# A change to a kernel

A Trainium2 kernel in raw Bass. Each change is traced through the code before it is run; then its result is given, and at the end why.

## The inputs

From the reference program:

~~~python
kernel_name = 'mk_adj_ffn_d2_adj_r2_13e86f'
~~~

The reference program's inputs, by name, type and shape:

~~~text
x: float32 [128, 128, 128]
adj: int32 [128, 128]
L0_gnn_W: float32 [128, 128]
L0_gnn_a: float32 [256, 1]
L0_ffn_gamma: float32 [128]
L0_ffn_beta: float32 [128]
L0_ffn_Wr: float32 [128, 8]
L0_ffn_br: float32 [8]
L0_ffn_W1: float32 [8, 128, 256]
L0_ffn_b1: float32 [8, 256]
L0_ffn_W2: float32 [8, 256, 128]
L0_ffn_b2: float32 [8, 128]
L1_gnn_W: float32 [128, 128]
L1_gnn_a: float32 [256, 1]
L1_ffn_router_w: float32 [32, 128]
L1_ffn_router_b: float32 [32]
L1_ffn_W1: float32 [32, 128, 32]
L1_ffn_b1: float32 [32, 32]
L1_ffn_W2: float32 [32, 32, 128]
L1_ffn_b2: float32 [32, 128]
~~~

## The kernel

This version passes the check below. Parts that the changes do not touch are left out, as marked.

~~~python
from contextlib import ExitStack
import concourse.bass as bass
from concourse import mybir
F32 = mybir.dt.float32
BF16 = mybir.dt.bfloat16
I32 = mybir.dt.int32
U32 = mybir.dt.uint32
ALU = mybir.AluOpType
ACT = mybir.ActivationFunctionType
AX = mybir.AxisListType
P = 128
NGRAPH = 128
G = 4
T = G * P
NG = NGRAPH // G
NTOK = NGRAPH * P
E0, H0 = 8, 256
E1, H1 = 32, 32
EPS = 1e-5
SLOPE = (0.2, 0.01)
# ... lines 21 to 38 stand in the diff
NX, NS, ND = 7, 10, 4
APART = 6
def first_of_two(n):
    return 0 if n % NS < (n - APART) % NS else 1
BATCH = [[(2 * b, 2) for b in range(NG // 2)] for l in range(2)]
ORDER = [(l * NG + g, k) for l in range(2) for g, k in BATCH[l]]
# ... lines 45 to 53 left out
RB = 4 * G
LOGITS = (T - G * E0, T - G * E1)
def program(nc, x, adj, W_0, a_0, gamma, beta, Wr, br, W1_0, b1_0, W2_0, b2_0,
            W_1, a_1, rw, rb, W1_1, b1_1, W2_1, b2_1, out):
    with ExitStack() as ctx:
        def sb(name, shape, dt=F32):
            return ctx.enter_context(nc.sbuf_tensor(name, shape, dt))
        sems = {}
        def sem(name):
            if name not in sems:
                sems[name] = ctx.enter_context(nc.semaphore(name))
            return sems[name]
        def after(eng, name, n, per=1, k=None):
            if n >= 0:
                eng.wait_ge(sem(name), per * n + (per if k is None else k))
        bank = [ctx.enter_context(nc.psum_tensor(f"bank{i}", [P, T], F32)) for i in range(8)]
        TP, XP, HB, SM = bank[0], bank[1], bank[4], bank[7]
# ... lines 71 to 102 left out
        cl = [sb("cl0", [P, E0]), sb("cl1", [P, E1])]
        brrow = sb("brrow", [P, E0])
        rw_row = sb("rw_row", [E1, P])
        rwT = sb("rwT", [P, E1])
# ... lines 107 to 113 stand in the diff
        iota = sb("iota", [P, E1 + 1])
        tcoli = sb("tcoli", [P, 2], I32)
        tcol = sb("tcol", [P, 2])
        regi = sb("regi", [P, E1 // 2], I32)
        regf = sb("regf", [P, E1 // 2])
        first = [sb(f"first{l}", [P, NB[l] // 2, 2]) for l in range(2)]
# ... lines 120 to 124 left out
        xT = sb("xT", [P, T])
        x1T = sb("x1T", [P, T])
# ... lines 127 to 145 left out
        staged = sb("staged", [P, NS, G, ROW + 1])
        stag = [staged[:, s, :, :] for s in range(NS)]
# ... lines 148 to 151 left out
        ma = sb("ma", [P, RB])
        mb = sb("mb", [P, RB])
        k1 = sb("k1", [P, RB])
        k2 = sb("k2", [P, RB])
        sd = sb("sd", [P, RB])
# ... lines 157 to 162 stand in the diff
        posoh = sb("posoh", [P, RB * NB[0]])
        dst = [sb(f"dst{s}", [P, RB], U32) for s in range(ND)]
        cnt = sb("cnt", [P, E1])
        cnti = sb("cnti", [P, E1], I32)
        ntsh = sb("ntsh", [P, E1], I32)
        cum = [sb(f"cum{s}", [P, 2 * E1]) for s in range(2)]
        ge = sb("ge", [P, 2, E1])
        gc = sb("gc", [P, 2, E1])
        bk = sb("bk", [P, 2])
        start = sb("start", [P, 2])
        off = sb("off", [P, 2])
        ohb = sb("ohb", [P, 2, E1])
        rb_ = sb("rb_", [P, E1])
        rbs = sb("rbs", [P, 2])
        sgs = sb("sgs", [P, 2])
        ta = sb("ta", [P, 2])
        tb = sb("tb", [P, 2])
        tc = sb("tc", [P, 2])
# ... lines 181 to 189 stand in the diff
            adj_i = raw("adj_i", [P, P], I32)
            adj_f = raw("adj_f", [P, P])
            arow = raw("arow", [P, 2, 2, P])
            wprod = raw("wprod", [P, 2, 2, P])
# ... lines 194 to 196 left out
            v1raw = raw("v1raw", [P, E1 * H1])
        NXI, NW, NO = 20, 6, 14
        with ExitStack() as first_mixture:
            def fm(name, shape):
                return first_mixture.enter_context(nc.sbuf_tensor(name, shape, F32))
# ... lines 202 to 209 left out
            st2 = [fm(f"st2_{s}", [P, 6]) for s in range(2)]
            mv2 = [fm(f"mv2_{s}", [P, 2, 2]) for s in range(2)]
            ve2 = fm("ve2", [P, 2])
# ... lines 213 to 225 stand in the diff
                skip_runtime_bounds_check_because="the table is made from counts of rows")[1]
        def column(engine, l, k, t, top):
            n = min(8, NTILE[l] - t)
            return numbers(engine, tab[l][2 * k + t // P:2 * k + t // P + 1, t % P:t % P + n], top)
# ... lines 230 to 232 left out
        vflat = vt[:, :, :].rearrange("p e c -> p (e c)")
# ... lines 234 to 237 left out
        def _(sp):
            def const(name, dst_, src):
                sp.dma_start(dst_, src).then_inc(sem(name), 16)
            def load(n):
# ... lines 242 to 256 stand in the diff
            for l, a in enumerate((a_0, a_1)):
                const("graph_in", arow[:, l, :, :], a.rearrange("(o k f) u -> o k (f u)", o=1, k=2).broadcast_to([P, 2, P]))
            const("adj_in", adj_i[:, :], adj)
            load(1)
            const("route_in", gcol[:, :], gamma.rearrange("(p u) -> p u", u=1))
            const("route_in", bcol[:, :], beta.rearrange("(p u) -> p u", u=1))
            const("route_in", wr_sb[:, :], Wr)
            const("route_in", brrow[:, :], br.rearrange("(u e) -> u e", u=1).broadcast_to([P, E0]))
            const("route_in", rw_row[:, :], rw)
            const("route_in", cl[1][:, :], rb.rearrange("(u e) -> u e", u=1).broadcast_to([P, E1]))
            const("w1_in", w1raw[:, :].rearrange("p (e h) -> p e h", e=E0), W1_0.rearrange("e d h -> d e h"))
            const("w1_in", b1row[:, :], b1_0.rearrange("e (c p) -> (e c) p", c=2))
            for n in range(2, NX):
                load(n)
            for c in range(2):
                const("w2_in", w2s[:, c * E0 * P:(c + 1) * E0 * P].rearrange("p (e d) -> p e d", e=E0),
                      W2_0[:, c * P:(c + 1) * P, :].rearrange("e p d -> p e d"))
# ... lines 274 to 282 stand in the diff
            pairs = [(a, b) for a in range(E0) for b in range(a + 1, E0)]
            for n in range(NX, NG):
                load(n)
                if n == NX + 1:
                    sp.wait_ge(sem("w1c"), 1)
                    sp.wait_ge(sem("spare"), 4)
                for k in range(max(2 * (n - NX - 1), 0), min(2 * (n - NX - 1) + 2, len(pairs))):
# ... lines 290 to 296 stand in the diff
            for t in range(NTILE[0]):
                if t >= NXI:
                    sp.wait_ge(*rows_out(t - NXI))
                if t % 8 == 0:
                    row = column(mybir.EngineType.SP, 0, 0, t, DUMMY[0])
                    wrow = column(mybir.EngineType.SP, 0, 1, t, (NB[0] - 1) * P)
                sp.dma_start(xi[t % NXI][:, :], xs0[bass.ds(row[t % 8], P), :]).then_inc(sem(f"tile_in{t % NXI}"), 16)
                after(sp, "gelu", t - NW)
                sp.dma_start(wt[t % NW][:, :], wpd[bass.ds(wrow[t % 8], P), :]).then_inc(sem(f"wt_in{t % NW}"), 16)
            for t in range(NTILE[0] - 15, NTILE[0], 2):
# ... lines 307 to 313 stand in the diff
                j, q = divmod(t, 4)
                if q == 0 and j >= NXQ:
                    sp.wait_ge(sem(f"stored{(j - NXQ) % NOQ}"), 16 * G * ((j - NXQ) // NOQ + 1))
                if t % 8 == 0:
                    row = column(mybir.EngineType.SP, 1, 0, t, DUMMY[1])
                sp.dma_start(xq[j % NXQ][:, q, :], xs1[bass.ds(row[t % 8], P), :]).then_inc(sem(f"tile_in{j % NXQ}"), 16)
            for s in range(NOQ):
                uses = sum(1 for j in range(QUADS) if j % NOQ == s)
                sp.wait_ge(sem(f"stored{s}"), 16 * G * uses)
        @block.gpsimd
        def _(pool):
            pool.memset(ident[:, :], 0.0).then_inc(sem("zeroed"), 1)
            pool.wait_ge(sem("zeroed"), 1)
            pool.affine_select(out=ident[:, :], in_=ident[:, :], compare_op=ALU.not_equal, fill=1.0, base=0,
                               pattern=[[-1, P]], channel_multiplier=1).then_inc(sem("ident"), 1)
# ... lines 329 to 333 left out
            def spreads(l, i):
# ... lines 335 to 340 left out
                if leaves:
                    m = n - 5
                    s = m % NS
                    if m >= NS:
                        pool.wait_ge(sem(f"scattered{s}"), 16 * G * (m // NS))
# ... lines 346 to 349 left out
                pool.tensor_tensor(ve[:, own], v, e, ALU.add).then_inc(sem("var_eps"), 1)
                after(pool, "var_eps", n + 1)
                if enters and leaves:
# ... lines 353 to 356 left out
                    to = bass.AP(tensor=lower.tensor, offset=lower.offset,
                                 ap=[list(whole), [half[0] + column_[1] - column_[0], 2], list(row)])
                    pool.tensor_tensor(to, ve[:, :].rearrange("p (h g) -> p h g", h=2),
                                       neghalf[:, :].rearrange("p (h g) -> p h g", h=2), ALU.pow).then_inc(sem("rstd"), 1)
                else:
                    to = stag[(n + 1) % NS][:, :, RA] if enters else stag[s][:, :, RS]
                    pool.tensor_tensor(to, ve[:, own], neghalf[:, own], ALU.pow).then_inc(sem("rstd"), 1)
                if leaves:
                    pool.iota(stag[s][:, :, ID].bitcast(I32), pattern=[[P, G]], base=T * (i - 5),
                              channel_multiplier=1).then_inc(sem("ids"), 1)
# ... lines 367 to 369 left out
                pool.memset(powers[:, e:e + 1], 2.0 ** (E0 - 1 - e))
            for k, (a, b) in enumerate((a, b) for a in range(E0) for b in range(a + 1, E0)):
                pool.memset(codes[:, k:k + 1], 2.0 ** (E0 - 1 - a) + 2.0 ** (E0 - 1 - b))
# ... lines 373 to 378 stand in the diff
            pool.wait_ge(sem("onesb"), 1)
            pool.affine_select(out=below[:, :], in_=onesb[:, :], compare_op=ALU.is_gt, fill=0.0, base=0,
                               pattern=[[1, P]], channel_multiplier=-1)
            pool.wait_ge(sem("pad"), 1)
            pool.memset(pad[:, ID:ID + 1].bitcast(I32), NOWHERE).then_inc(sem("pad"), 1)
            pool.memset(vt[:, :, :], 0.0).then_inc(sem("vt_zero"), 1)
            def scatter(n, half):
                l, g = divmod(n, NG)
                s, b = n % NS, OF_GROUP[n]
                after(pool, "dst", b)
                after(pool, "ids", n)
                for q in (2 * half, 2 * half + 1):
                    c = (n - ORDER[b][0]) * G + q
                    pool.indirect_dma_start(out=xs[l], out_offset=bass.IndirectOffsetOnAxis(ap=dst[b % ND][:, c:c + 1], axis=0),
                                            in_=stag[s][:, q, 0:ROW], in_offset=None).then_inc(sem(f"scattered{s}"), 16)
            def graph_layer(l):
# ... lines 395 to 400 left out
                for i in range(max(leave) + 1):
                    if (0, 5)[l] <= i < NG + 5:
                        spreads(l, i)
                    if l == 0 and i == 3:
                        pool.wait_ge(sem("b2_in"), 16)
                        pool.tensor_scalar(b2s[:, :], b2raw[:, :], -1.0, None, ALU.add).then_inc(sem("b2_less"), 1)
# ... lines 407 to 417 left out
            for j in range(len(TWOS) + 1):
                if j < len(TWOS):
# ... lines 420 to 422 left out
                    pool.tensor_tensor(ve2[:, 0:k], mv2[j % 2][:, 0:k, 1], eps[:, 0, 0:k], ALU.add).then_inc(sem("x2_ve"), 1)
# ... lines 424 to 431 left out
            for j in range(QUADS):
                after(pool, "oq", j)
                for q in range(4):
                    pool.indirect_dma_start(out=orow, out_offset=bass.IndirectOffsetOnAxis(
                        ap=xq[j % NXQ][:, q, ID:ID + 1].bitcast(U32), axis=0),
                        in_=oq[j % NOQ][:, q, :], in_offset=None, bounds_check=NTOK - 1,
                        oob_is_err=False).then_inc(sem(f"stored{j % NOQ}"), 16)
        @block.vector
        def _(dve):
            links = [0]
            def link(op):
                op.then_inc(sem("link"), 1)
                links[0] += 1
                dve.wait_ge(sem("link"), links[0])
            def settled():
                dve.wait_ge(sem("link"), links[0])
            def mark(op):
                op.then_inc(sem("link"), 1)
                links[0] += 1
                return op
# ... lines 452 to 463 left out
            def spread_parts(i):
# ... lines 465 to 474 left out
                def three():
                    settled()
                    after(dve, "var_eps", i)
                    dve.scalar_tensor_tensor(var[:, own], sm[:, own], 1.0 / P, qm[:, own], ALU.mult, ALU.add).then_inc(sem("moments"), 1)
# ... lines 479 to 494 left out
            dve.tensor_scalar(mask[1][:, :], adj_f[:, :], 0.0, MASKED, ALU.is_equal, ALU.mult).then_inc(sem("mask"), 1)
            dve.wait_ge(sem("wcat_ps"), 1)
            for l in range(2):
                o = l * (P + 2)
                dve.tensor_copy(wcat[l][:, :], SM[:, o:o + P])
                dve.tensor_copy(wa1[l][:, :], SM[:, o + P:o + P + 1].broadcast_to([P, P]))
                last = dve.tensor_copy(wa2[l][:, :], SM[:, o + P + 1:o + P + 2].broadcast_to([P, P]))
            last.then_inc(sem("wcat"), 1)
            def routing_weights(part):
                if part == 0:
                    dve.wait_ge(sem("route_in"), 16 * 6)
                    link(dve.tensor_scalar(gk[:, :], gcol[:, :], (1.0 + EPS) ** -0.5, None, ALU.mult))
                    dve.tensor_scalar(wrg[:, :], wr_sb[:, :], gk[:, 0:1], None, ALU.mult).then_inc(sem("gk"), 1)
# ... lines 508 to 510 left out
                else:
                    dve.wait_ge(sem("wrc_ps"), 1)
                    dve.tensor_copy(wrc[0][:, :], SM[:, 0:E0])
                    dve.tensor_copy(wrc[1][:, :], SM[:, E0:E0 + E1])
                    dve.tensor_tensor(cl[0][:, :], SM[:, E0 + E1:E0 + E1 + E0], brrow[:, :], ALU.add).then_inc(sem("wrc"), 1)
# ... lines 516 to 532 stand in the diff
                link(dve.memset(shift[:, :, 1], -(P - 1.0)))
            def expert_weights(part):
                if part == 0:
                    link(dve.memset(bdiag[:, :, :], 0.0))
# ... lines 537 to 539 left out
                elif part == 3:
                    dve.wait_ge(sem("w1_in"), 16 * 2)
                    dve.tensor_scalar(w1g[:, :], w1raw[:, :], gk[:, 0:1], None, ALU.mult).then_inc(sem("w1g"), 1)
                elif part == 1:
                    dve.wait_ge(sem("b1_ps"), 1)
                    dve.tensor_tensor(b1t[:, :], AB[1][0:E0 * 2, 0:P], b1row[:, :], ALU.add).then_inc(sem("b1t"), 1)
# ... lines 546 to 561 left out
            def residual(n):
                l = n // NG
                after(dve, "er", n)
                if n >= NS:
                    dve.wait_ge(sem(f"scattered{n % NS}"), 16 * G * (n // NS))
                to = stag[n % NS][:, :, 0:P]
                if l == 0:
                    link(dve.scalar_tensor_tensor(qq[:, :, :], ee[:, :, :], 1.0, xb[n % NX][:, :, 0:P], ALU.min, ALU.add))
                    dve.tensor_tensor(to, qq[:, :, :], rl[:, :, :], ALU.add).then_inc(sem("x1"), 1)
                else:
                    dve.tensor_tensor(to, xb[n % NX][:, :, 0:P], rl[:, :, :], ALU.add).then_inc(sem("x1"), 1)
            def scores(n):
# ... lines 574 to 577 left out
                dve.scalar_tensor_tensor(nm[:, :], nmax[:, :], SLOPE[l], nmax[:, :], ALU.mult, ALU.min).then_inc(sem("nm"), 1)
            def ge3(t, k, E):
                return t[:, 0:k * G * E].rearrange("p (g e) -> p g e", e=E)
            def logits(n):
# ... lines 582 to 586 left out
                dve.tensor_tensor(ge3(lgb, k, E)[:, o:o + G, :], SM[:, LOGITS[n // NG]:LOGITS[n // NG] + G * E].rearrange("p (g e) -> p g e", g=G),
                                  stag[n % NS][:, :, RS:RS + 1].broadcast_to([P, G, E]), ALU.mult).then_inc(sem("lg"), 1)
# ... lines 589 to 603 left out
            def second0(b, k):
                E = E0
                L = ge3(lg, k, E)
                link(dve.tensor_tensor(ge3(la, k, E), rows(powers, k, E), wide(k1, k, E), ALU.is_equal))
                link(dve.scalar_tensor_tensor(L, ge3(la, k, E), -1e38, L, ALU.mult, ALU.add))
                best(L, k, E, powers, mb, k2)
            def pair0(b, k):
                w = k * G
                mark(dve.tensor_tensor(ka[:, 0:w], k1[:, 0:w], k2[:, 0:w], ALU.add))
                dve.tensor_tensor(sd[:, 0:w], k1[:, 0:w], k2[:, 0:w], ALU.is_gt)
                after(dve, "th", b - 1)
                mark(dve.tensor_tensor(hd[:, 0:w], ma[:, 0:w], mb[:, 0:w], ALU.subtract))
                settled()
                dve.scalar_tensor_tensor(hd[:, 0:w], sd[:, 0:w], 0.5, hd[:, 0:w], ALU.subtract, ALU.mult).then_inc(sem("hd"), 1)
                after(dve, "rank_ps", b - 1)
                dve.tensor_tensor(ge3(oh, k, NB[0]), rows(codes, k, NB[0]), wide(ka, k, NB[0]), ALU.is_equal).then_inc(sem("oh"), 1)
            def route1(b, k):
                E = E1
                link(dve.tensor_tensor(ge3(lg, k, E), ge3(lgb, k, E), rows(cl[1], k, E), ALU.add))
# ... lines 623 to 628 stand in the diff
                B = NB[l]
                after(dve, "rank_ps", b)
                r = SM[:, 0:(w + 1) * B].rearrange("p (g e) -> p g e", e=B)
                old, new = base[b % 2], base[(b + 1) % 2]
                dve.tensor_tensor(new[:, 0:B], old[:, 0:B], r[:, w, :], ALU.add).then_inc(sem("base"), 1)
                dve.tensor_tensor(ge3(pos, k, B), r[:, 0:w, :], old[:, 0:B].unsqueeze(1).broadcast_to([P, w, B]),
                                  ALU.add).then_inc(sem("ranks_read"), 1)
                if l == 0:
                    after(dve, "th", b)
                    h = 0
                    while h < k:
                        s = (g + h) % NS
                        run = min(k - h, NS - s)
                        t = th[:, h * G:(h + run) * G].rearrange("p (r g) -> p r g", g=G)
# ... lines 643 to 648 stand in the diff
                    for m in range(ORDER[b - ND][0], sum(ORDER[b - ND])):
                        dve.wait_ge(sem(f"scattered{m % NS}"), 16 * G * (m // NS + 1))
                with nc.allow_low_precision(reason="row numbers are whole and below 2**24"):
                    dve.reduce_sum(dst[b % ND][:, 0:w], ge3(posoh, k, B), AX.X,
                                   apply_absolute_value=True).then_inc(sem("dst"), 1)
                after(dve, "base", b)
            def tile_table(l):
                B = NB[l]
                end = base[len(BATCH[0]) % 2 if l == 0 else len(ORDER) % 2][:, 0:B]
# ... lines 658 to 667 stand in the diff
                link(dve.tensor_copy(cum[0][:, E1:E1 + B], ntsh[:, 0:B]))
                for k in range(5):
                    a, d = cum[k % 2], cum[(k + 1) % 2]
                    link(dve.tensor_tensor(d[:, E1:E1 + B], a[:, E1:E1 + B], a[:, E1 - 2 ** k:E1 - 2 ** k + B], ALU.add))
                c = cum[1][:, E1:E1 + B].unsqueeze(1).broadcast_to([P, 2, B])
                link(dve.tensor_tensor(ge[:, :, 0:B], tcol[:, :].unsqueeze(2).broadcast_to([P, 2, B]), c, ALU.is_ge))
# ... lines 674 to 693 stand in the diff
                    for thr in (13.0, 18.0, 22.0, 25.0, 27.0):
                        link(dve.scalar_tensor_tensor(ta[:, :], bk[:, :], thr, ta[:, :], ALU.is_ge, ALU.add))
                    dve.tensor_scalar(tabf[0][:, 2, :], ta[:, :], float(P), None, ALU.mult)
                    link(dve.tensor_scalar(tb[:, :], ta[:, :], -0.5, 7.5, ALU.mult, ALU.add))
                    link(dve.tensor_tensor(tb[:, :], tb[:, :], ta[:, :], ALU.mult))
                    link(dve.tensor_tensor(tc[:, :], bk[:, :], tb[:, :], ALU.subtract))
                    link(dve.scalar_tensor_tensor(td[:, :], tc[:, :], 1.0, ta[:, :], ALU.add, ALU.add))
                    last = dve.tensor_scalar(tabf[0][:, 3, :], td[:, :], float(P), None, ALU.mult)
# ... lines 702 to 704 left out
                dve.tensor_copy(tab[l][0:n, :], SM[0:n, 0:P]).then_inc(sem("table"), 1)
            def graph_layer(l):
                at = 0 if l == 0 else len(BATCH[0])
                for i in range(NG + 8):
# ... lines 709 to 732 left out
                    if i == 4:
                        dve.tensor_copy(base[at % 2][:, 0:NB[l]],
                                        first[l][:, :, :].rearrange("p a b -> p (a b)")).then_inc(sem("base0"), 1)
# ... lines 736 to 766 left out
            def scaled(t):
                dve.wait_ge(sem(f"tile_in{t % NXI}"), 16 * (t // NXI + 1))
                after(dve, "xn_ps", t - 2)
                dve.tensor_scalar(xn[t % 2][:, :], xi[t % NXI][:, 0:P], xi[t % NXI][:, RS:RS + 1], None,
                                  ALU.mult).then_inc(sem("xn"), 1)
            experts = [[], []]
            def biased(t, h):
# ... lines 774 to 778 left out
                dve.scalar_tensor_tensor(to, b2s[:, bass.ds(experts[h][t % 8], P)], x[:, (WLO, WHI)[h]:(WLO, WHI)[h] + 1],
                                         x[:, 0:P] if h == 0 else to, ALU.mult, ALU.add).then_inc(sem("biased"), 1)
            scaled(0)
            dve.wait_ge(sem("b2_less"), 1)
            for i in range(NTILE[0] + 5):
# ... lines 784 to 797 left out
                if 0 <= t < NTILE[0]:
# ... lines 799 to 802 left out
                    dve.scalar_tensor_tensor(ya[t % 2][:, :], YB[t % 2][:, 0:P], xi[s][:, WLO:WLO + 1], xr[t % 3][:, :],
                                             ALU.mult, ALU.add).then_inc(sem("ya"), 1)
                if 0 <= i - 3 < NTILE[0]:
                    biased(i - 3, 0)
                if 0 <= t < NTILE[0]:
                    after(dve, "ya", t)
                    dve.scalar_tensor_tensor(ob[:, t % NO, 0:P], YB[t % 2][:, P:2 * P], xi[s][:, WHI:WHI + 1], ya[t % 2][:, :],
                                             ALU.mult, ALU.add).then_inc(sem("l2_read"), 1)
                if 0 <= i - 3 < NTILE[0]:
# ... lines 812 to 820 left out
            for i in range(QUADS + 2):
                j = i
                if j < QUADS:
                    dve.wait_ge(sem(f"tile_in{j % NXQ}"), 16 * (len(range(j % NXQ, NTILE[0], NXI)) + 4 * (j // NXQ + 1)))
                    after(dve, "xq_ps", j - 1)
                    dve.tensor_tensor(xnq[:, :, :], xq[j % NXQ][:, :, 0:P],
# ... lines 827 to 836 stand in the diff
            act.wait_ge(sem("ident"), 1)
            act.activation(identb[:, :], ident[:, :], ACT.Copy).then_inc(sem("identb"), 1)
            def spare(k):
                after(act, "spare_ps", k)
                if k < 4:
# ... lines 842 to 849 stand in the diff
                    n = l * NG + i
                    if 0 <= i - 1 < NG:
                        after(act, "tx_ps", n - 1)
                        after(act, "s_ps", n - 2)
                        act.activation(xT[:, :], TP[:, :], ACT.Copy).then_inc(sem("xT"), 1)
# ... lines 855 to 858 left out
                    if 0 <= i - 2 < NG:
# ... lines 860 to 863 left out
                        for q in range(G):
                            act.activation(p1[:, q, :], S[:, q, :], ACT.Exp, bias=nm[:, q:q + 1])
# ... lines 866 to 880 left out
                    if 0 <= i - 5 < NG:
                        after(act, "x1_ps", n - 5)
                        after(act, "lg_ps", n - 6)
                        act.activation(x1T[:, :], XP[:, :], ACT.Copy).then_inc(sem("x1T"), 1)
                    if i < NG:
# ... lines 886 to 889 left out
                        for q in range(G):
                            inverse = stag[n % NS][:, q, RA:RA + 1] if l == 0 else xb[n % NX][:, q, P:XW]
                            last = act.activation(xs_[:, q, :], xb[n % NX][:, q, 0:P], ACT.Copy, scale=inverse)
                        last.then_inc(sem("xn_g"), 1)
                    if 0 <= i - 1 < NG:
# ... lines 895 to 897 left out
                        act.activation(hg[m % 3][:, :], HB[:, :], ACT.Copy).then_inc(sem("hg"), 1)
                    if 0 <= i - 2 < NG:
                        after(act, "pt_ps", n - 2)
                        after(act, "att_ps", n - 3)
# ... lines 902 to 908 stand in the diff
            for t in range(NTILE[0]):
                after(act, "l1", t)
                after(act, "l2", t - 2)
                for j in range(4):
                    c = (j // 2) * EW + H0 + j % 2
                    last = act.activation(hT[t % 2][:, j, :], HID[t % 2][:, j, :], ACT.Gelu, bias=wt[t % NW][:, c:c + 1])
                last.then_inc(sem("gelu"), 1)
# ... lines 916 to 937 stand in the diff
            for i in range(QUADS + 1):
                if 2 <= i + 1 < QUADS:
                    copies(i + 1)
                if i < QUADS:
                    after(act, "xq_ps", i)
                    after(act, "hq_ps", i - 1)
                    act.activation(xnqT[:, :], TQ[:, :], ACT.Copy).then_inc(sem("xnqT"), 1)
# ... lines 945 to 949 left out
        def _(pe):
            pe.wait_ge(sem("wraw"), 1)
            for l in range(2):
                last = pe.matmul(SM[:, l * (P + 2):(l + 1) * (P + 2)], cmat[:, :], wraw[l][:, :], start=(l == 0), stop=(l == 1),
                                 skip_group_check=True)
            last.then_inc(sem("wcat_ps"), 1)
            pe.wait_ge(sem("identb"), 1)
            def routing_weights(part):
# ... lines 958 to 965 left out
                pe.matmul(SM[:, E0 + E1:E0 + E1 + E0], bcol[:, 0:1].broadcast_to([P, P]), wr_sb[:, :], start=False, stop=True,
                          skip_group_check=True).then_inc(sem("wrc_ps"), 1)
# ... lines 968 to 978 left out
            def spare(k):
                if k < 4:
                    pe.wait_ge(sem("w1g"), 1)
                    pe.matmul(TP[:, :], cmat[:, :], w1g[:, k * T:(k + 1) * T], start=True, stop=True).then_inc(sem("spare_ps"), 1)
# ... lines 983 to 990 left out
            def graph_layer(l):
                E = (E0, E1)[l]
                B = NB[l]
                for i in range(NG + 8):
                    n = l * NG + i
                    if 0 <= i - 1 < NG:
# ... lines 997 to 1002 left out
                        for q in range(G):
                            c = slice(q * P, (q + 1) * P)
                            last = pe.matmul(HB[:, c], xT[:, c], wcat[l][:, :], start=(q == 0), stop=(q == G - 1),
                                             skip_group_check=True)
# ... lines 1007 to 1016 left out
                        pe.matmul(S[:, :], wa2[l][:, :], xT[:, :], start=False, stop=True,
                                  skip_group_check=True).then_inc(sem("s_ps"), 1)
                    if 0 <= i - 3 < NG:
# ... lines 1020 to 1025 left out
                        for q in range(G):
                            c = slice(q * P, (q + 1) * P)
                            last = pe.matmul(AB[m % 2][:, c], pt[:, c], hg[m % 3][:, c], start=(q == 0), stop=(q == G - 1),
                                             skip_group_check=True)
# ... lines 1030 to 1076 left out
            pe.wait_ge(sem("table"), 1)
            pe.wait_ge(sem("w2_in"), 16 * 2)
            for i in range(NTILE[0] + 3):
# ... lines 1080 to 1084 left out
                if 0 <= i - 1 < NTILE[0]:
# ... lines 1086 to 1089 left out
                    for j in range(4):
                        c = (j // 2) * EW + (j % 2) * P
                        last = pe.matmul(HID[t % 2][:, j, :], wt[t % NW][:, c:c + P], xnT[t % 2][:, :], start=(j == 0),
                                         stop=(j == 3), skip_group_check=True)
                    last.then_inc(sem("l1"), 1)
                if i >= 3:
                    t = i - 3
                    expert = [numbers(mybir.EngineType.PE, tab[0][2 * h + 4 + t // P:2 * h + 5 + t // P, t % P:t % P + 1], (E0 - 1) * P)[0]
# ... lines 1098 to 1100 left out
                    for h in range(2):
                        e = expert[h]
                        to = YB[t % 2][:, h * P:(h + 1) * P]
                        for c in range(2):
                            last = pe.matmul(to, hT[t % 2][:, 2 * h + c, :], w2s[:, bass.ds(e + c * E0 * P, P)],
# ... lines 1106 to 1113 stand in the diff
                    after(pe, "xnq", j)
                    after(pe, "xnqT", j - 1)
# ... lines 1116 to 1129 stand in the diff
                    after(pe, "vq", j)
# ... lines 1131 to 1137 stand in the diff
        "L0_ffn_b1", "L0_ffn_W2", "L0_ffn_b2", "L1_gnn_W", "L1_gnn_a", "L1_ffn_router_w", "L1_ffn_router_b",
        "L1_ffn_W1", "L1_ffn_b1", "L1_ffn_W2", "L1_ffn_b2"]
def kernel(**inputs):
    import numpy as np
# ... lines 1142 to 1153 left out
~~~

## The check

Each version is built for the chip and then run in the instruction-level simulator with its race detector on. The run must end, and the outputs must be finite and agree with the reference within bounds. A version can fail by a data race, a semaphore race, a deadlock, NaN or inf, wrong values, a read of memory that it has not written, or a refusal by the build. The simulator fills memory that was never written with NaN and refuses most reads of bytes that still belong to an earlier tile.

## Change 1, to the kernel above

~~~diff
--- before.py
+++ after.py
@@ -21,18 +21,23 @@
 MASKED = -(2.0 ** 100)
 REGION = NTOK + 2 * P
 NB = (E0 * (E0 - 1) // 2, E1)
-NTILE = (NTOK // P + NB[0] - 1, NTOK // P + NB[1])
+MEET = 2 * NTOK - 2048
+NU = (NB[0], E1 // 2 + 1)
+NTILE = ((NTOK - NU[0]) // P + NU[0], (NTOK - NU[1]) // P + NU[1])
+NFILL = (NB[0], E1 // 2)
+SPFILL = (16, 9)
 QUADS = NTILE[1] // 4
 SECOND = {i: i - 2 for i in range(3, QUADS + 2)}
 SECOND[1] = 0
-DUMMY = (NB[0] // 2 * REGION, NB[1] // 2 * REGION)
+DUMMY = (NB[0] // 2 * REGION, (E1 // 2 - 1) * MEET + NTOK + P)
 ROW = 132
 WLO, WHI, RS, ID = 128, 129, 130, 131
 RA = ROW
 NOWHERE = 1 << 20
 EW = H0 + 2
 PW = 2 * EW
-VW = H1 + 1 + P
+HW = 64 + H1 + 1
+VW = HW + 1 + P
 XW = P + 1
 TWOS = [(t, 2) for t in range(0, NTILE[0] - 1, 2)] + [(t, 1) for t in range(NTILE[0] // 2 * 2, NTILE[0])]
 OF_TILE = [(j, t - a) for j, (a, k) in enumerate(TWOS) for t in range(a, a + k)]
@@ -107,7 +112,7 @@
         w1c = sb("w1c", [P, E0, EW])
         w2s = sb("w2s", [P, E0 * H0])
         b2s = sb("b2s", [P, E0 * P])
-        vt = sb("vt", [P, E1, VW])
+        vt = sb("vt", [P, E1 // 2, VW])
         revi = sb("revi", [P, E1], I32)
         rev = sb("rev", [P, E1])
         iotai = sb("iotai", [P, E1 + 1], I32)
@@ -157,6 +162,8 @@
         hd = sb("hd", [P, RB])
         th = sb("th", [P, RB])
         ka = sb("ka", [P, RB])
+        oddi = sb("oddi", [P, RB], I32)
+        odd = sb("odd", [P, RB])
         oh = sb("oh", [P, RB * NB[0]], BF16)
         base = [sb(f"base{s}", [P, E1]) for s in range(2)]
         pos = sb("pos", [P, RB * NB[0]])
@@ -181,9 +188,12 @@
         td = sb("td", [P, 2])
         fillf = sb("fillf", [P, E1])
         filli = [sb(f"filli{l}", [P, E1], I32) for l in range(2)]
+        cntu = sb("cntu", [P, NU[1]])
+        meeti = sb("meeti", [P, E1 // 2], I32)
+        meet = sb("meet", [P, E1 // 2])
         tabf = [sb(f"tabf{l}", [P, 4, 2]) for l in range(2)]
         tab = [sb(f"tab{l}", [8, P], I32) for l in range(2)]
-        hqT = [sb(f"hqT{s}", [H1 + 1, T]) for s in range(2)]
+        hqT = [sb(f"hqT{s}", [HW, T]) for s in range(2)]
         with ExitStack() as early:
             def raw(name, shape, dt=F32):
                 return early.enter_context(nc.sbuf_tensor(name, shape, dt))
@@ -213,13 +223,15 @@
         TX = [bank[0][:, 0:P], bank[1][:, 0:P]]
         HID = [bank[2][:, :].rearrange("p (j s) -> p j s", j=4), bank[3][:, :].rearrange("p (j s) -> p j s", j=4)]
         YB = [bank[4][:, 0:2 * P], bank[5][:, 0:2 * P]]
-        NXQ, NOQ, NVQ = 12, 8, 5
+        NXQ, NOQ, NVQ = 10, 5, 4
         xq = [sb(f"xq{s}", [P, G, ROW]) for s in range(NXQ)]
         xnq = sb("xnq", [P, G, P])
         xnqT = sb("xnqT", [P, T])
-        vq = [sb(f"vq{s}", [P, G, H1 + 1]) for s in range(NVQ)]
+        vq = [sb(f"vq{s}", [P, G, VW]) for s in range(NVQ)]
+        ta_q = sb("ta_q", [P, G, P])
+        tb_q = sb("tb_q", [P, G, P])
         oq = [sb(f"oq{s}", [P, G, P]) for s in range(NOQ)]
-        TQ, HQ, YQ = bank[0], bank[1:3], bank[3:5]
+        TQ, HQ, YQ = bank[0], bank[1:3], (bank[3:5], bank[5:7])
         def numbers(engine, ap, top):
             return nc.values_load_multi_w_load_instructions(
                 ap, engines=[engine], min_val=0, max_val=top,
@@ -242,15 +254,15 @@
                 l, g = divmod(n, NG)
                 after(sp, "x1", n - NX)
                 sp.dma_start(xb[n % NX][:, :, 0:(P, XW)[l]], xg[l][g]).then_inc(sem(f"x_in{n % NX}"), 16)
-            def fills(l, half):
+            def fills(l):
                 sp.wait_ge(sem("fill_row"), l + 1)
-                for r in numbers(mybir.EngineType.SP, filli[l][0:1, 16 * half:min(16 * half + 16, NB[l])], DUMMY[l] - P):
+                for r in numbers(mybir.EngineType.SP, filli[l][0:1, 0:SPFILL[l]], DUMMY[l] - P):
                     sp.dma_start(xs[l][bass.ds(r, P), :], pad[:, :]).then_inc(sem(f"filled{l}"), 16)
             def scattered(l):
                 for s in range(NS):
                     uses = sum(1 for n in range((l + 1) * NG) if n % NS == s)
                     sp.wait_ge(sem(f"scattered{s}"), 16 * G * uses)
-                sp.wait_ge(sem(f"filled{l}"), 16 * (NB[l] + 1))
+                sp.wait_ge(sem(f"filled{l}"), 16 * (NFILL[l] + 1))
             load(0)
             const("graph_in", wraw[0][:, 0:P], W_0)
             const("graph_in", wraw[1][:, 0:P], W_1)
@@ -274,9 +286,11 @@
             const("b2_in", b2raw[:, :], b2_0.rearrange("(u e) d -> u (e d)", u=1).broadcast_to([P, E0 * P]))
             const("v_in", v1raw[:, :].rearrange("p (e h) -> p e h", e=E1), W1_1.rearrange("e d h -> d e h"))
             sp.wait_ge(sem("vt_zero"), 1)
-            const("v2_in", vt[0:H1, :, H1 + 1:VW], W2_1.rearrange("e h d -> h e d"))
-            const("v2_in", vt[H1:H1 + 1, :, H1 + 1:VW], b2_1.rearrange("(u e) d -> u e d", u=1))
-            sp.dma_start(vt[0:H1, :, H1], b1_1.rearrange("e h -> h e"), allow_slow_non_contiguous=True).then_inc(sem("v2_in"), 16)
+            for h in range(2):
+                const("v2_in", vt[64 * h:64 * h + H1, :, HW + 1:VW], W2_1.rearrange("(k b) h d -> b h k d", b=2)[h])
+                const("v2_in", vt[64 * h + H1:64 * h + H1 + 1, :, HW + 1:VW], b2_1.rearrange("(u k b) d -> b u k d", u=1, b=2)[h])
+                sp.dma_start(vt[64 * h:64 * h + H1, :, HW], b1_1.rearrange("(k b) h -> b h k", b=2)[h],
+                             allow_slow_non_contiguous=True).then_inc(sem("v2_in"), 16)
             sp.wait_ge(sem("pad"), 2)
             for l in range(2):
                 sp.dma_start(xs[l][DUMMY[l]:DUMMY[l] + P, :], pad[:, :]).then_inc(sem(f"filled{l}"), 16)
@@ -290,7 +304,7 @@
                     for h in range(2):
                         sp.dma_start(wpd[k * P:(k + 1) * P, h * EW:(h + 1) * EW],
                                      w1c[:, pairs[k][h], :]).then_inc(sem("wpd"), 16)
-            fills(0, 0)
+            fills(0)
             scattered(0)
             sp.wait_ge(sem("wpd"), 16 * 2 * len(pairs))
             sp.wait_ge(sem("table"), 1)
@@ -307,7 +321,7 @@
                 sp.wait_ge(*rows_out(t))
             for n in range(NG, 2 * NG):
                 load(n)
-            fills(1, 0)
+            fills(1)
             scattered(1)
             sp.wait_ge(sem("table"), 2)
             for t in range(NTILE[1]):
@@ -373,6 +387,7 @@
             pool.iota(revi[:, :], pattern=[[-1, E1]], base=E1, channel_multiplier=0)
             pool.iota(iotai[:, :], pattern=[[1, E1 + 1]], base=0, channel_multiplier=0)
             pool.iota(tcoli[:, :], pattern=[[P, 2]], base=0, channel_multiplier=1)
+            pool.iota(meeti[:, :], pattern=[[MEET, E1 // 2]], base=0, channel_multiplier=0)
             pool.iota(regi[:, :], pattern=[[REGION, E1 // 2]], base=0, channel_multiplier=0).then_inc(sem("iotas"), 1)
             pool.memset(onesb[:, :], 1.0).then_inc(sem("onesb"), 1)
             pool.memset(pad[:, :], 0.0).then_inc(sem("pad"), 1)
@@ -516,17 +531,23 @@
             def tables(part):
                 if part == 1:
                     return numbers_ready()
-                for s in range(2):
-                    dve.memset(hqT[s][H1:H1 + 1, :], 1.0)
+                dve.wait_ge(sem("vt_zero"), 1)
+                dve.memset(vt[H1:H1 + 1, :, HW], 1.0)
+                dve.memset(vt[64 + H1:HW, :, HW], 1.0).then_inc(sem("vt_one"), 1)
             def numbers_ready():
                 dve.wait_ge(sem("iotas"), 1)
                 dve.tensor_copy(rev[:, :], revi[:, :])
                 dve.tensor_copy(iota[:, :], iotai[:, :])
                 dve.tensor_copy(tcol[:, :], tcoli[:, :])
+                dve.tensor_copy(meet[:, :], meeti[:, :])
                 link(dve.tensor_copy(regf[:, :], regi[:, :]))
-                for l in range(2):
-                    dve.tensor_copy(first[l][:, :, 0], regf[:, 0:NB[l] // 2])
-                    dve.tensor_scalar(first[l][:, :, 1], regf[:, 0:NB[l] // 2], -1.0, -(REGION - 1.0), ALU.mult, ALU.add)
+                dve.tensor_copy(first[0][:, :, 0], regf[:, 0:NB[0] // 2])
+                dve.tensor_scalar(first[0][:, :, 1], regf[:, 0:NB[0] // 2], -1.0, -(REGION - 1.0), ALU.mult, ALU.add)
+                k = E1 // 2 - 1
+                dve.tensor_scalar(first[1][:, 0:k, 0], meet[:, 0:k], -1.0, -(NTOK - 1.0), ALU.mult, ALU.add)
+                dve.tensor_scalar(first[1][:, 0:k, 1], meet[:, 0:k], float(NTOK), None, ALU.add)
+                dve.memset(first[1][:, k:k + 1, 0], float(k * MEET))
+                dve.memset(first[1][:, k:k + 1, 1], -(DUMMY[1] - 1.0))
                 dve.memset(sgn[:, :, 0], 1.0)
                 dve.memset(sgn[:, :, 1], -1.0)
                 dve.memset(shift[:, :, 0], 0.0)
@@ -623,6 +644,9 @@
                 best(ge3(lg, k, E), k, E, rev, ma, k1)
                 after(dve, "rank_ps", b - 1)
                 dve.tensor_tensor(ge3(oh, k, E), rows(rev, k, E), wide(k1, k, E), ALU.is_equal).then_inc(sem("oh"), 1)
+                link(dve.tensor_copy(oddi[:, 0:k * G], k1[:, 0:k * G]))
+                link(dve.tensor_scalar(oddi[:, 0:k * G], oddi[:, 0:k * G], 1, None, ALU.bitwise_and))
+                mark(dve.tensor_copy(odd[:, 0:k * G], oddi[:, 0:k * G]))
             def places(b):
                 g, k = ORDER[b]
                 l, w = g // NG, k * G
@@ -643,6 +667,15 @@
                         dve.tensor_scalar(staged[:, s:s + run, :, WLO], t, 0.5, 0.5, ALU.mult, ALU.add)
                         dve.tensor_scalar(staged[:, s:s + run, :, WHI], t, -0.5, 0.5, ALU.mult, ALU.add)
                         h += run
+                else:
+                    h = 0
+                    while h < k:
+                        s = (g + h) % NS
+                        run = min(k - h, NS - s)
+                        t = odd[:, h * G:(h + run) * G].rearrange("p (r g) -> p r g", g=G)
+                        dve.tensor_scalar(staged[:, s:s + run, :, WLO], t, -1.0, 1.0, ALU.mult, ALU.add)
+                        dve.tensor_copy(staged[:, s:s + run, :, WHI], t)
+                        h += run
                 after(dve, "ranks_read", b)
                 link(dve.tensor_tensor(ge3(posoh, k, B), ge3(pos, k, B), ge3(oh, k, B), ALU.mult))
                 if b >= ND:
@@ -658,10 +691,23 @@
                 f = first[l][:, :, :].rearrange("p a b -> p (a b)")
                 s = sgn[:, :, :].rearrange("p a b -> p (a b)")[:, 0:B]
                 sh = shift[:, :, :].rearrange("p a b -> p (a b)")[:, 0:B]
-                link(dve.tensor_tensor(fillf[:, 0:B], end, s, ALU.mult))
-                dve.tensor_tensor(filli[l][:, 0:B], fillf[:, 0:B], sh, ALU.add).then_inc(sem("fill_row"), 1)
-                link(dve.tensor_tensor(cnt[:, 0:B], end, f, ALU.subtract))
-                link(dve.tensor_scalar(cnti[:, 0:B], cnt[:, 0:B], P - 1.0, None, ALU.add))
+                U = NU[l]
+                if l == 0:
+                    link(dve.tensor_tensor(fillf[:, 0:B], end, s, ALU.mult))
+                    dve.tensor_tensor(filli[l][:, 0:B], fillf[:, 0:B], sh, ALU.add).then_inc(sem("fill_row"), 1)
+                    link(dve.tensor_tensor(cnt[:, 0:B], end, f, ALU.subtract))
+                    link(dve.tensor_scalar(cnti[:, 0:B], cnt[:, 0:B], P - 1.0, None, ALU.add))
+                else:
+                    K = B // 2 - 1
+                    ends = end.rearrange("p (k b) -> p k b", b=2)
+                    dve.tensor_copy(filli[l][:, 0:K], ends[:, 0:K, 1])
+                    dve.tensor_copy(filli[l][:, K:K + 1], ends[:, K, 0:1]).then_inc(sem("fill_row"), 1)
+                    link(dve.tensor_tensor(cnt[:, 0:B], end, f, ALU.subtract))
+                    counts = cnt[:, 0:B].rearrange("p (k b) -> p k b", b=2)
+                    dve.tensor_copy(cntu[:, K:U], cnt[:, 2 * K:B])
+                    link(dve.tensor_tensor(cntu[:, 0:K], counts[:, 0:K, 0], counts[:, 0:K, 1], ALU.add))
+                    link(dve.tensor_scalar(cnti[:, 0:U], cntu[:, 0:U], P - 1.0, None, ALU.add))
+                B = U
                 for c in range(2):
                     dve.memset(cum[c][:, 0:E1], 0.0)
                 link(dve.tensor_scalar(ntsh[:, 0:B], cnti[:, 0:B], 7, None, ALU.logical_shift_right))
@@ -674,20 +720,30 @@
                 link(dve.tensor_tensor(gc[:, :, 0:B], ge[:, :, 0:B], c, ALU.mult))
                 dve.reduce_sum(bk[:, :], ge[:, :, 0:B], AX.X)
                 link(dve.reduce_max(start[:, :], gc[:, :, 0:B], AX.X))
-                link(dve.tensor_tensor(rb_[:, 0:B], f, s, ALU.mult))
-                link(dve.tensor_tensor(rb_[:, 0:B], rb_[:, 0:B], sh, ALU.add))
+                if l == 0:
+                    link(dve.tensor_tensor(rb_[:, 0:B], f, s, ALU.mult))
+                    link(dve.tensor_tensor(rb_[:, 0:B], rb_[:, 0:B], sh, ALU.add))
+                else:
+                    dve.tensor_scalar(rb_[:, 0:K], ends[:, 0:K, 0], -1.0, 1.0, ALU.mult, ALU.add)
+                    dve.memset(rb_[:, K:K + 1], float(K * MEET))
+                    link(dve.tensor_scalar(rb_[:, K + 1:U], ends[:, K, 1:2], -1.0, 1.0, ALU.mult, ALU.add))
                 dve.tensor_tensor(off[:, :], tcol[:, :], start[:, :], ALU.subtract)
                 link(dve.tensor_tensor(ohb[:, :, 0:B], iota[:, 0:B].unsqueeze(1).broadcast_to([P, 2, B]),
                                        bk[:, :].unsqueeze(2).broadcast_to([P, 2, B]), ALU.is_equal))
-                dve.tensor_tensor(ge[:, :, 0:B], ohb[:, :, 0:B], rb_[:, 0:B].unsqueeze(1).broadcast_to([P, 2, B]), ALU.mult)
-                link(dve.tensor_tensor(gc[:, :, 0:B], ohb[:, :, 0:B], s.unsqueeze(1).broadcast_to([P, 2, B]), ALU.mult))
-                dve.reduce_sum(rbs[:, :], ge[:, :, 0:B], AX.X)
-                link(dve.reduce_sum(sgs[:, :], gc[:, :, 0:B], AX.X))
-                link(dve.tensor_tensor(ta[:, :], off[:, :], sgs[:, :], ALU.mult))
-                link(dve.scalar_tensor_tensor(tb[:, :], ta[:, :], float(P), rbs[:, :], ALU.mult, ALU.add))
+                op = dve.tensor_tensor(ge[:, :, 0:B], ohb[:, :, 0:B], rb_[:, 0:B].unsqueeze(1).broadcast_to([P, 2, B]), ALU.mult)
+                if l == 0:
+                    link(dve.tensor_tensor(gc[:, :, 0:B], ohb[:, :, 0:B], s.unsqueeze(1).broadcast_to([P, 2, B]), ALU.mult))
+                    dve.reduce_sum(rbs[:, :], ge[:, :, 0:B], AX.X)
+                    link(dve.reduce_sum(sgs[:, :], gc[:, :, 0:B], AX.X))
+                    link(dve.tensor_tensor(ta[:, :], off[:, :], sgs[:, :], ALU.mult))
+                    link(dve.scalar_tensor_tensor(tb[:, :], ta[:, :], float(P), rbs[:, :], ALU.mult, ALU.add))
+                else:
+                    link(op)
+                    link(dve.reduce_sum(rbs[:, :], ge[:, :, 0:B], AX.X))
+                    link(dve.scalar_tensor_tensor(tb[:, :], off[:, :], float(P), rbs[:, :], ALU.mult, ALU.add))
                 link(dve.tensor_scalar(ta[:, :], bk[:, :], float(B), float(DUMMY[l]), ALU.is_equal, ALU.mult))
                 dve.tensor_tensor(tabf[l][:, 0, :], ta[:, :], tb[:, :], ALU.add)
-                link(dve.tensor_scalar(bk[:, :], bk[:, :], B - 1.0, None, ALU.min))
+                link(dve.tensor_scalar(bk[:, :], bk[:, :], (NB[0], E1 // 2)[l] - 1.0, None, ALU.min))
                 last = dve.tensor_scalar(tabf[l][:, 1, :], bk[:, :], float((P, VW)[l]), None, ALU.mult)
                 if l == 0:
                     link(dve.tensor_scalar(ta[:, :], bk[:, :], 7.0, None, ALU.is_ge))
@@ -827,10 +883,20 @@
                                       xq[j % NXQ][:, :, RS:RS + 1].broadcast_to([P, G, P]), ALU.mult).then_inc(sem("xnq"), 1)
                 j = SECOND.get(i, -1)
                 if j >= 0:
+                    ya_q, yb_q = (Y[j % 2][:, :].rearrange("p (g f) -> p g f", g=G) for Y in YQ)
+                    row = xq[j % NXQ]
                     after(dve, "yq", j)
+                    for q in range(G):
+                        dve.tensor_scalar(ta_q[:, q, :], ya_q[:, q, :], row[:, q, WLO:WLO + 1], None, ALU.mult).then_inc(sem("ta_q"), 1)
+                    for q in range(G):
+                        after(dve, "ta_q", G * j + q)
+                        op = dve.scalar_tensor_tensor(tb_q[:, q, :], yb_q[:, q, :], row[:, q, WHI:WHI + 1], ta_q[:, q, :],
+                                                      ALU.mult, ALU.add)
+                    op.then_inc(sem("tb_q"), 1)
                     if j >= NOQ:
                         dve.wait_ge(sem(f"stored{j % NOQ}"), 16 * 4 * (j // NOQ))
-                    dve.scalar_tensor_tensor(oq[j % NOQ][:, :, :], YQ[j % 2][:, :].rearrange("p (g f) -> p g f", g=G), 0.0, xq[j % NXQ][:, :, 0:P], ALU.max,
+                    after(dve, "tb_q", j)
+                    dve.scalar_tensor_tensor(oq[j % NOQ][:, :, :], tb_q[:, :, :], 0.0, row[:, :, 0:P], ALU.max,
                                              ALU.add).then_inc(sem("oq"), 1)
         @block.scalar
         def _(act):
@@ -842,8 +908,9 @@
                     act.activation(w1c[:, 2 * k:2 * k + 2, 0:H0], TP[:, :].rearrange("p (e h) -> p e h", e=2),
                                    ACT.Copy).then_inc(sem("spare"), 1)
                 else:
-                    act.wait_ge(sem("v2_in"), 16 * 3)
-                    act.activation(vt[:, (k - 4) * 16:(k - 3) * 16, 0:H1], TP[:, :].rearrange("p (e h) -> p e h", e=16),
+                    act.wait_ge(sem("v2_in"), 16 * 6)
+                    act.activation(vt[:, (k - 4) * 8:(k - 3) * 8, 0:P].rearrange("p k (b h) -> p k b h", b=2)[:, :, :, 0:H1],
+                                   TP[:, :].rearrange("p (k b h) -> p k b h", k=8, b=2),
                                    ACT.Copy).then_inc(sem("spare"), 1)
             def graph_layer(l):
                 for i in range(NG + 8):
@@ -902,7 +969,7 @@
                         act.activation(pt[:, :], XP[:, :], ACT.Copy).then_inc(sem("pt"), 1)
             def fills(l):
                 act.wait_ge(sem("fill_row"), l + 1)
-                for r in numbers(mybir.EngineType.Activation, filli[l][0:1, 16:NB[l]], DUMMY[l] - P):
+                for r in numbers(mybir.EngineType.Activation, filli[l][0:1, SPFILL[l]:NFILL[l]], DUMMY[l] - P):
                     act.dma_start(xs[l][bass.ds(r, P), :], pad[:, :]).then_inc(sem(f"filled{l}"), 16)
             graph_layer(0)
             fills(0)
@@ -916,22 +983,22 @@
             graph_layer(1)
             fills(1)
             act.wait_ge(sem("table"), 2)
-            act.wait_ge(sem("v2_in"), 16 * 3)
+            act.wait_ge(sem("v2_in"), 16 * 6)
             def copies(j):
                 if j % 2 == 0:
-                    expert[:] = column(mybir.EngineType.Activation, 1, 1, 4 * j, (E1 - 1) * VW)
-                after(act, "hq_ps", j - NVQ)
-                after(act, "hqT", j - NVQ)
+                    expert[:] = column(mybir.EngineType.Activation, 1, 1, 4 * j, (E1 // 2 - 1) * VW)
+                after(act, "yq", j - NVQ)
                 for q in range(4):
-                    last = act.activation(vq[j % NVQ][:, q, :], vflat[:, bass.ds(expert[4 * (j % 2) + q], H1 + 1)], ACT.Copy)
+                    last = act.activation(vq[j % NVQ][:, q, :], vflat[:, bass.ds(expert[4 * (j % 2) + q], VW)], ACT.Copy)
                 last.then_inc(sem("vq"), 1)
             def inner(j):
                 after(act, "hq_ps", j)
                 after(act, "yq", j - 2)
                 for q in range(4):
                     c = slice(q * P, (q + 1) * P)
-                    last = act.activation(hqT[j % 2][0:H1, c], HQ[j % 2][0:H1, c], ACT.Relu, bias=vq[j % NVQ][0:H1, q, H1:H1 + 1])
+                    last = act.activation(hqT[j % 2][:, c], HQ[j % 2][0:HW, c], ACT.Relu, bias=vq[j % NVQ][0:HW, q, HW:HW + 1])
                 last.then_inc(sem("hqT"), 1)
+            act.wait_ge(sem("vt_one"), 1)
             expert = []
             copies(0)
             copies(1)
@@ -1106,8 +1173,6 @@
                                              start=(h == 0 and c == 0), stop=(h == 1 and c == 1), skip_group_check=True)
                     last.then_inc(sem("l2"), 1)
             graph_layer(1)
-            pe.wait_ge(sem("table"), 2)
-            pe.wait_ge(sem("v2_in"), 16 * 3)
             for i in range(QUADS + 2):
                 j = i
                 if j < QUADS:
@@ -1116,14 +1181,14 @@
                     turn(TQ, xnq, "xq_ps")
                 j = SECOND.get(i, -1)
                 if j >= 0:
-                    if j % 2 == 0:
-                        expert = column(mybir.EngineType.PE, 1, 1, 4 * j, (E1 - 1) * VW)
                     after(pe, "hqT", j)
                     after(pe, "oq", j - 2)
-                    for q in range(4):
-                        last = pe.matmul(YQ[j % 2][:, q * P:(q + 1) * P], hqT[j % 2][0:H1 + 1, q * P:(q + 1) * P],
-                                         vflat[0:H1 + 1, bass.ds(expert[4 * (j % 2) + q] + (H1 + 1), P)], start=(q == 0), stop=(q == 3),
-                                         skip_group_check=True)
+                    for h in range(2):
+                        rows_ = slice(64 * h, 64 * h + H1 + 1)
+                        for q in range(4):
+                            last = pe.matmul(YQ[h][j % 2][:, q * P:(q + 1) * P], hqT[j % 2][rows_, q * P:(q + 1) * P],
+                                             vq[j % NVQ][rows_, q, HW + 1:VW], start=(q == 0), stop=(q == 3),
+                                             skip_group_check=True)
                     last.then_inc(sem("yq"), 1)
                 j = i
                 if j < QUADS:
@@ -1131,7 +1196,7 @@
                     after(pe, "xnqT", j)
                     after(pe, "hqT", j - 2)
                     for q in range(4):
-                        last = pe.matmul(HQ[j % 2][0:H1, q * P:(q + 1) * P], vq[j % NVQ][:, q, 0:H1],
+                        last = pe.matmul(HQ[j % 2][0:HW, q * P:(q + 1) * P], vq[j % NVQ][:, q, 0:HW],
                                          xnqT[:, q * P:(q + 1) * P], start=(q == 0), stop=(q == 3), skip_group_check=True)
                     last.then_inc(sem("hq_ps"), 1)
 _INS = ["x", "adj", "L0_gnn_W", "L0_gnn_a", "L0_ffn_gamma", "L0_ffn_beta", "L0_ffn_Wr", "L0_ffn_br", "L0_ffn_W1",
~~~

### Trace

1. The diff, in order.
 - Constants: `MEET`=30720, `NU`=(28,17), `NTILE`=(155,144), `QUADS`=36, `NFILL`=(28,16), `SPFILL`, `DUMMY[1]`, `HW`=97, `VW`=226.
 - Buffers: `vt` [P,16,226]; new `oddi`, `odd`, `cntu`, `meeti`, `meet`, `ta_q`, `tb_q`; `hqT` 97 rows; rings 10/5/4; `YQ` on banks 3-6.
 - SP: `fills(l)`, the `filled` count, six `v2_in` DMAs.
 - Pool: one iota.
 - DVE: `tables` (`vt_one`), `first[1]`, parity in `route1`, `WLO`/`WHI` in `places`, `tile_table` for layer 1, a two-part combine in the last loop.
 - ACT: `spare`, `fills`, `copies`, `inner`.
 - PE: two waits removed, `YQ` matmuls by halves.

2. Tile bound. `(16384-17)//128 + 17` = 127+17 = 144, the most tiles that 17 units can need in all. Layer 0 gives 127+28 = 155, as before. QUADS = 36, and `SECOND` maps 1→0 and 3→1 up to 37→35, within `range(QUADS + 2)`. Consistent.

3. Row layout of layer 1. Even expert of pair k<15 starts at `-(k*MEET + NTOK-1)` and descends in absolute value; odd ascends from `k*MEET + NTOK`. They meet at one boundary, so a unit occupies `[kM+16384-ce, kM+16384+co)`. Expert 30 ascends from 15·MEET; 31 descends from DUMMY-1. DUMMY[1] = 460800+16384+128 = 477312. Does 14's odd run reach 15·MEET? Only above 14336 rows less the fill, far from an ordinary routing. Row numbers stay below 2^24.

4. Fills. Rows `ends[:,0:15,1]` and `ends[:,15,0]` give 16 rows; SP takes 0:9, ACT 9:16; with the pad DMA this is 17 increments, matching `16 * (NFILL[l] + 1)`. The greatest start is 15·MEET+NTOK = DUMMY-P, the stated top. Unit 16 runs into the pad at DUMMY. Both copies into `filli` are on DVE, the later carrying `fill_row`. This closes for real units.

5. `vt`. Pool zeroes it; SP and DVE wait for `vt_zero`. DVE writes ones at column 97 in partitions 32 and 96; the six DMAs touch partitions 0:32 and 64:96 in that column, and columns 98:226. ACT writes columns 0:32 and 64:96 of each pair, 8 pairs per 512 values of `TP`. ACT waits for `v2_in` 96 and `vt_one` before `copies`. Thus rows 32 and 96 of `hqT` become Relu(0+1)=1, and rows 33..63 become 0. Every byte that `vq` takes has a writer.

6. PE. `rows_` are 0:33 and 64:97 for both operands, starting at row-tile positions 0 and 64. The two halves write different banks (3/4 against 5/6), so the row-tile collision that the Trainium skill's PSUM page describes needs a shared bank and does not arise. `yq` is on the last matmul; MATMULs complete in program order by the TensorE page. The removed `table` and `v2_in` waits served the PE's reads of `tab` and `vflat`; those reads are gone, and `vq` arrives through `vq`/`hqT`. Reuse of `vq` waits on `yq` j-4, the last reader.

7. Space. `vt` -6144 B, `xq` -4224, `oq` -6144, `vq` 2640→14464 (+11824), `ta_q`/`tb_q` +4096, small tiles about +330: near -260 bytes net. No growth.

8. Last DVE loop. `ta_q` is counted 4j+q+1, so `after(dve, "ta_q", G*j+q)` matches. `tb_q` is incremented once per j, on the last of four. `oq` reuse waits `stored` for the previous use: j=5 waits 64 on slot 0. Good.

9. Parity: `rev` is 32-e, so bit 0 equals that of e; the copy to int and `bitwise_and` are legal on VectorE. `odd` is marked, and `places` comes in a later stage whose calls are left out.

10. `tile_table`, real tiles. K=15, U=17: `cntu[:,15:17]` takes `cnt[30:32]`, the rest takes pair sums. Even end is `-(kM+16383)+ce`, so `rb_ = -end+1 = kM+16384-ce`, the low row. Unit 16: end = -(DUMMY-1)+c, `rb_` = DUMMY-c. Five doubling steps cover 17 units, ending in `cum[1]`. The row is off·128 + rb. Correct for bk in 0..16.

11. What does a tile past the last unit get? Suppose the units use 137 tiles. At t=137 all 17 `ge` are 1, so bk=17, `start`=137, off=0; `ohb` matches none of 0..16, so `rbs`=0. `ta` = DUMMY, row = DUMMY. At t=138 off=1. In layer 0, `link(dve.tensor_tensor(ta[:, :], off[:, :], sgs[:, :], ALU.mult))` has `sgs`=0 and removes off. The new layer-1 branch has `scalar_tensor_tensor(tb[:, :], off[:, :], float(P), rbs[:, :], ALU.mult, ALU.add)`, with no such factor. So tb=128 and `tabf` row = DUMMY+128; at t=143 it is DUMMY+768.

12. Does any line clamp that? `ta` is computed from `bk` and only added; the `min` touches `bk` after the row is formed. `column(..., DUMMY[1])` states a top of DUMMY, with `skip_runtime_bounds_check_because`, so the value is not clamped. SP then executes `xs1[bass.ds(row[t % 8], P), :]`. The only pad written is `xs[l][DUMMY[l]:DUMMY[l] + P, :]`. Scatters stay below DUMMY, and fills end there too. Rows from DUMMY+128 on have no writer. The size of `xs1` stands in lines left out: either the read leaves the tensor, or it takes bytes never written.

13. Are there two such tiles? Slack per unit averages about half a tile over 17 units: 128 + 8.4 ≈ 136 used of 144, and empty units use fewer. Only totals of 143 or 144 would avoid it, needing nearly every unit to waste almost a whole tile. With about 136, t=137..143 read past the pad. `for t in range(NTILE[1])` loads every one.

14. Forecast. The parity, `vt`, bank and count changes close. The missing cancellation of `off` for spare tiles is met on every schedule, at SP's load in the final phase, before any compute on those rows. It should show as an out-of-bounds or never-written read of `xs1`; NaN downstream is the alternative name if the read itself is allowed.

Verdict before the run: it reads memory that it has not written, or goes out of bounds (chance of passing: 6 in 100).

### Result

The version failed with a data race.

~~~text
RaceCondition: Single-core race (core 0)
READ(odd) without proper synchronization with prior op WRITE(odd) which is DVE instruction #3201, but this READ is only synchronized with DVE instructions through #3200.
Prior Instruction I-15757 : DVE TensorCopy wait:S[link]>=711 out=[dt.float32@odd_set:[[16, 128], [1, 8]]] in=[dt.int32@oddi_set:[[16, 128], [1, 8]]]  update:S[link]++1
Current Instruction I-15761 : DVE TensorScalarPtr out=[dt.float32@staged_set+1192:[[5320, 128], [133, 8]]] in=[dt.float32@odd_set:[[16, 128], [1, 8]], -1, 1] op0=AluOpType.mult reverse0=False op1=AluOpType.add reverse1=False apply_transpose=False is_tensor_scalar_addr=False is_scalar_tensor_tensor=False is_tensor_tensor_scan=False negate_second_output=False 
~~~

## Trying a fix

The prior instruction, I-15757, is the DVE copy of `oddi` into `odd`. Its own wait is `link` >= 711, and it is DVE instruction #3201. The read, I-15761, is the `WLO` `tensor_scalar` of `places`, synchronized only through #3200. Change 1 wrapped the copy in `mark`, which increments `link` but waits for nothing, and the new `else` branch has no `settled()` before reading. Queue order does not make the write visible. A repair can wait for the copy's increment; `link` at the only writer covers the `WLO` and `WHI` reads on every slot run. Separately, steps 11 and 12 hold: spare tiles keep `off`, giving rows above `DUMMY[1]`. Summing `ohb` into `sgs` gives 1 for a unit and 0 for a spare tile, which cancels it.

~~~diff
--- before.py
+++ after.py
@@ -647,5 +647,5 @@
                 link(dve.tensor_copy(oddi[:, 0:k * G], k1[:, 0:k * G]))
                 link(dve.tensor_scalar(oddi[:, 0:k * G], oddi[:, 0:k * G], 1, None, ALU.bitwise_and))
-                mark(dve.tensor_copy(odd[:, 0:k * G], oddi[:, 0:k * G]))
+                link(dve.tensor_copy(odd[:, 0:k * G], oddi[:, 0:k * G]))
             def places(b):
                 g, k = ORDER[b]
@@ -740,6 +740,8 @@
                 else:
                     link(op)
-                    link(dve.reduce_sum(rbs[:, :], ge[:, :, 0:B], AX.X))
-                    link(dve.scalar_tensor_tensor(tb[:, :], off[:, :], float(P), rbs[:, :], ALU.mult, ALU.add))
+                    dve.reduce_sum(rbs[:, :], ge[:, :, 0:B], AX.X)
+                    link(dve.reduce_sum(sgs[:, :], ohb[:, :, 0:B], AX.X))
+                    link(dve.tensor_tensor(ta[:, :], off[:, :], sgs[:, :], ALU.mult))
+                    link(dve.scalar_tensor_tensor(tb[:, :], ta[:, :], float(P), rbs[:, :], ALU.mult, ALU.add))
                 link(dve.tensor_scalar(ta[:, :], bk[:, :], float(B), float(DUMMY[l]), ALU.is_equal, ALU.mult))
                 dve.tensor_tensor(tabf[l][:, 0, :], ta[:, :], tb[:, :], ALU.add)
~~~

The wait on `link` now stands between the write of `odd` and all its reads. `mark` already counted that increment, so this hunk leaves later totals equal. Spare tiles all take row `DUMMY[1]`, and real tiles keep `off`, since `sgs` is 1. The patch allocates nothing and adds only DVE waits on earlier DVE work, so it adds no cycle. The remaining risk is a later fault in the new final phase or in lines left out, hidden until now. Chance of passing: 77 in 100.

The patched version passed the check.

The run confirms that no race on `odd` remains and that the version passes; it was not run on a chip. The patch cures the fault. DVE now waits in `route1`, right after the copy; a wait in `places`, before the reads, would also do. The `sgs` hunk follows from the printed arithmetic, but no run tested it alone, so its need is not proven.

## Why change 1 failed

The deciding rule is the checker's, and the Trainium skill's VectorE page agrees: DRAIN does not make a same-engine read-after-write safe. A wait must be released only after the write, or a later compute instruction of the same engine, has completed; so the patch's `reduce_sum` into `rbs` needs no increment of its own, because the `link` on the next `reduce_sum` covers it. The `rank_ps` wait gives no such order: it likely follows `oh`, whose increment comes before the three parity operations.

Before the change the printed lines of `places` had no such read in layer 1: they wrote `WLO` and `WHI` only in layer 0.

On a chip, the same page measured that one intervening DVE op removes the stale read, and two `tensor_tensor` adds (`new`, `pos`) stand between. So likely only the checker objects, though the page offers a measurement, not a guarantee.

The trace in hindsight. Step 9 went wrong: "`odd` is marked, and `places` comes in a later stage whose calls are left out." It took a later stage, or the increment itself, for ordering. The printed `def mark(op)` has no wait, and the start of `places` through the `WLO` write shows only the `rank_ps` wait and, in the layer-0 branch alone, `after(dve, "th", b)`, which protects `th`. Step 14's "parity ... changes close" repeats the error.

The spare-tile fault of steps 11 to 13 follows from the printed arithmetic. No run showed it: the race came in layer 1's last batch, before the table, and the patched version mends both at once. The counts in steps 2 and 7 hold on recount.

To carry over. When a change adds a value that is produced on VectorE and read later on the same engine, find an explicit drain between write and read, or a wait there that is released only after that write, or a later VectorE compute instruction, has completed. An increment alone is not a wait. A wait on another engine released by an earlier increment does not cover it.
